# A change to a kernel

A Trainium2 kernel in raw Bass. Each change is traced through the code before it is run; then its result is given, and at the end why.

## The kernel

This version passes the check below. Parts that the changes do not touch are left out, as marked.

~~~python
from contextlib import ExitStack
import concourse.bass as bass
from concourse import mybir
ALU = mybir.AluOpType
ACT = mybir.ActivationFunctionType
AX = mybir.AxisListType
F32 = mybir.dt.float32
F32R = mybir.dt.float32r
U32 = mybir.dt.uint32
P = 128
EPS = 1e-5
PSUM_BANK = 512
# ... lines 13 to 22 left out
    def run(self, emit, *tickets, signal=None, by=1):
        self.wait(*tickets)
        self.steps.append(("do", emit, signal, by))
        if signal is None:
            return None
        self.semaphore(signal)
        self.counts[signal] = self.counts.get(signal, 0) + by
        return signal, self.counts[signal]
# ... lines 31 to 38 left out
def flamingo_two_layers(nc, a, out):
    x_dram, ctx_dram = a["x"], a["ctx_1024"]
    NSEQ, SEQ, D = x_dram.shape
    _, NKEY, _ = ctx_dram.shape
    INNER0 = a["L0_xattn_Wq"].shape[1]
    NEXP, _, TWOH0 = a["L0_ffn_Wl1"].shape
    HID1 = a["L1_ffn_w1"].shape[2]
    DK0, DK1 = 64, 8
    NH0, NH1 = INNER0 // DK0, D // DK1
    GS = 4
    NG = NSEQ // GS
    GT = GS * SEQ
    GK = GS * NKEY
    CTX_ROWS = NSEQ * NKEY
    CTX_BLOCKS = (CTX_ROWS + P - 1) // P
    ROW1 = 32
    UH = 8
    V1_WINDOW = 12
    assert SEQ == P and D == P and GT == PSUM_BANK and NH0 == UH and NH1 == 2 * UH
    assert TWOH0 == 4 * P and HID1 == 2 * P and NEXP == 8
    with ExitStack() as stack:
        def sbuf(name, shape, dt=F32):
            return stack.enter_context(nc.sbuf_tensor(name, shape, dt))
        semaphores = {}
        def semaphore(name):
            if name not in semaphores:
                semaphores[name] = stack.enter_context(nc.semaphore(name))
# ... lines 66 to 72 left out
        def load(lane, dst, src, name, scattered=False):
            return lane.run(lambda e: e.dma_start(dst, src, allow_slow_non_contiguous=scattered),
                            signal="in_" + name, by=16)
        x_res = sbuf("x_res", [P, NSEQ, D])
        ident = sbuf("ident", [P, P])
        iota8 = sbuf("iota8", [P, NEXP])
        head_mask = sbuf("head_mask", [P, 4])
        gates_raw = sbuf("gates_raw", [P, 4])
        gates = sbuf("gates", [P, 4])
# ... lines 82 to 96 stand in the diff
        bo = [sbuf("bo0", [P, D]), sbuf("bo1", [P, D])]
        up_h = sbuf("up_h", [P, NEXP, TWOH0], F32R)
        up_l = sbuf("up_l", [P, NEXP, TWOH0], F32R)
        down = [sbuf("down0", [P, NEXP, 2, D]), sbuf("down1", [P, NEXP, 2, D])]
        up_bias = sbuf("up_bias", [P, NEXP, 4])
        down_bias = sbuf("down_bias", [P, GS, D])
        router = [sbuf(f"router{l}", [P, NEXP]) for l in (0, 1)]
        router_h = [sbuf(f"router{l}_h", [P, NEXP], F32R) for l in (0, 1)]
        router_l = [sbuf(f"router{l}_l", [P, NEXP], F32R) for l in (0, 1)]
        router_b = sbuf("router_b", [P, NEXP])
        select_b = sbuf("select_b", [P, NEXP])
        stats = sbuf("stats", [P, 2, GS, 6])
        mean_var = sbuf("mean_var", [P, 2, GS, 2])
        rstd = sbuf("rstd", [P, 2, GS])
# ... lines 111 to 124 stand in the diff
        top_idx = sbuf("top_idx", [P, 2, GS, 8], U32)
        top_idf = sbuf("top_idf", [P, 2, GS, 2])
        hot1 = sbuf("hot1", [P, 2, GS, NEXP])
        hot2 = sbuf("hot2", [P, 2, GS, NEXP])
# ... lines 129 to 131 left out
        lead_w = sbuf("lead_w", [P, 2, GS])
        ew = sbuf("ew", [P, 2, GS, 32])
        ew_t = sbuf("ew_t", [P, 2, P])
# ... lines 135 to 143 stand in the diff
        k1_diag = sbuf("k1_diag", [P, 2, 2, GS, 4, NKEY], F32R)
        banks = stack.enter_context(nc.psum_tensor("banks", [P, PSUM_BANKS, PSUM_BANK], F32))
        def past(tickets, n, *rest, first=None):
            return first if n < 0 else tickets[(n, *rest) if rest else n]
        def split_weight(lane, name, stage, hi, lo, *after):
            th = lane.run(lambda e: e.tensor_copy(hi, stage), *after, signal=name + "_hi")
            return lane.run(lambda e: e.tensor_tensor(lo, stage, hi.bitcast(F32), ALU.subtract), th,
                            signal=name + "_lo")
        raw = [view[:, i, j, :] for view in (acted, hidden) for i in (0, 1) for j in (0, 1)]
# ... lines 153 to 159 stand in the diff
        t_ctx_full = load(act, ctx_stage[:, 0:full_blocks, :],
                          ctx_flat[0:full_blocks * P, :].rearrange("(n p) d -> p n d", p=P), "ctx")
        tail = CTX_ROWS - full_blocks * P
# ... lines 163 to 182 stand in the diff
        t_ident0 = pool.run(lambda e: e.memset(ident[:, :], 0.0), signal="ident")
        t_ident = pool.run(lambda e: e.affine_select(
            out=ident[:, :], in_=ident[:, :], compare_op=ALU.not_equal, fill=1.0, base=0,
            pattern=[[-1, P]], channel_multiplier=1), t_ident0, signal="ident")
        t_mhalf = pool.run(lambda e: e.memset(minus_half[:, :], -0.5), signal="constants")
# ... lines 188 to 195 stand in the diff
            q = head_mask[ROW1 * i:ROW1 * (i + 1), :]
            t_q = pool.run(lambda e, q=q: e.affine_select(
                out=q, in_=q, compare_op=ALU.is_ge, fill=0.0, base=0, pattern=[[-DK1, 4]], channel_multiplier=1),
                t_mask, signal="head_mask_part")
            t_mask_last = pool.run(lambda e, q=q: e.affine_select(
                out=q, in_=q, compare_op=ALU.is_ge, fill=0.0, base=DK1 - 1, pattern=[[DK1, 4]],
                channel_multiplier=-1), t_q, signal="head_mask_part")
        t_mask = t_mask_last
        t_const = pool.run(lambda e: e.memset(ew[:, :, :, :], 0.0), t_mask, signal="constants")
# ... lines 205 to 211 stand in the diff
                                                          ALU.mult), t_g0, t_bo[l], signal="bo_gated")
                  for l in (0, 1)]
        GEN = (6, 7)
        gen_free = {6: None, 7: None}
        gen_turn = [0]
        def gen_bank():
            n = GEN[gen_turn[0] % 2]
            gen_turn[0] += 1
            return n, gen_free[n]
        t_ctx_t = []
        for first in range(0, CTX_BLOCKS, 4):
            n, free = gen_bank()
            last = min(first + 4, CTX_BLOCKS)
            for j in range(first, last):
                rows = min(P, CTX_ROWS - j * P)
                t = pe.run(lambda e, j=j, rows=rows, n=n, first=first: e.transpose(
                    banks[:, n, (j - first) * P:(j - first) * P + rows], ctx_stage[0:rows, j, :],
                    ident[0:rows, 0:rows]), free, t_ident, t_ctx_full, t_ctx_tail,
                    signal="ctx_transposed" if j == last - 1 else None)
            c0, c1 = first * P, min(last * P, CTX_ROWS)
            th = act.run(lambda e, n=n, c0=c0, c1=c1: e.activation(ctx_th[:, c0:c1], banks[:, n, 0:c1 - c0],
                                                                   ACT.Copy), t, signal="ctx_th")
            tl = dve.run(lambda e, n=n, c0=c0, c1=c1: e.tensor_tensor(
                ctx_tl[:, c0:c1], banks[:, n, 0:c1 - c0], ctx_th[:, c0:c1].bitcast(F32), ALU.subtract), th,
                signal="ctx_tl")
            gen_free[n] = tl
            t_ctx_t.append(tl)
        t_ctx_all_transposed = t
# ... lines 240 to 252 stand in the diff
        def load_experts(layer, after):
            width = TWOH0 if layer == 0 else HID1
            src_up = a["L0_ffn_Wl1"] if layer == 0 else a["L1_ffn_w1"]
            src_down = a["L0_ffn_Wl2"] if layer == 0 else a["L1_ffn_w2"]
            t_small["down", layer] = load(sync, down[layer][:, :, :, :],
                                          src_down.rearrange("e (t p) d -> p e t d", p=P), f"down{layer}")
            src_router = a["L0_ffn_Wr"] if layer == 0 else a["L1_ffn_router_w"]
            t_r = load(sync, router[layer][:, :], src_router.rearrange("n d -> d n"), f"router{layer}",
                       scattered=True)
            t_small["router", layer] = split_weight(pool, f"router{layer}", router[layer][:, :],
                                                    router_h[layer][:, :], router_l[layer][:, :], t_r)
            if layer == 0:
                load(sync, up_bias[:, :, :], a["L0_ffn_bl1"].rearrange("e (t p) -> p e t", p=P), "moe_bias",
                     scattered=True)
                for i in range(4):
                    sync.wait(t_db_zero)
                    load(sync, down_bias[32 * i:32 * i + NEXP, i, :], a["L0_ffn_bl2"], "moe_bias")
                load(sync, router_b[:, :], a["L0_ffn_br"].partition_broadcast(P), "moe_bias")
                t_small["bias"] = load(sync, select_b[:, :], a["L0_ffn_biases_N"].partition_broadcast(P),
                                       "moe_bias")
            for e8 in range(NEXP):
                slot = e8 % 2
                stage = up_raw[:, slot, 0:width]
                first_after = up_raw_free.get(slot)
                t_in = sync.run(lambda e, stage=stage, e8=e8: e.dma_start(stage, src_up[e8]), first_after,
                                *(after if e8 == 0 else ()), signal=f"in_up_slot{slot}", by=16)
                t_up[layer, e8] = split_weight(pool, "up_split", stage, up_h[:, e8, 0:width],
                                               up_l[:, e8, 0:width], t_in, *(after if e8 == 0 else ()))
                up_raw_free[slot] = t_up[layer, e8]
        x_ready = {b: t_x[b // GS] for b in range(NSEQ)}
        x_read = {b: None for b in range(NSEQ)}
        xt_done = {0: None, 1: None}
        xt_ready = {}
        norm_turn = [0]
        def layernorm_group(g):
# ... lines 288 to 290 left out
            for j, b in enumerate(seqs):
                t_stats = dve.run(lambda e, b=b, j=j: e.bn_stats(stats[:, s, j, :], x_res[:, b, :]), x_ready[b],
# ... lines 293 to 296 left out
            t_eps = pool.run(lambda e: e.tensor_scalar(rstd[:, s, :], mean_var[:, s, :, 1], EPS, None, ALU.add),
# ... lines 298 to 302 left out
        def normalize(g, s):
            for j in range(GS):
                b = g * GS + j
                t = dve.run(lambda e, b=b, j=j: e.tensor_scalar(
                    x_norm[:, s, j, :], x_res[:, b, :], mean_var[:, s, j, 0:1], rstd[:, s, j:j + 1],
                    ALU.subtract, ALU.mult), norm_ready[s], ln_free[s], x_ready[b], signal="ln_out")
                x_read[b] = t
            norm_ready[s] = t
        def transpose_norm(s):
            t_norm = norm_ready[s]
            n, free = gen_bank()
            for j in range(GS):
                t = pe.run(lambda e, j=j: e.transpose(banks[:, n, j * P:(j + 1) * P], x_norm[:, s, j, :],
                                                      ident[:, :]), t_norm, free, t_ident,
                           signal="ln_transposed" if j == GS - 1 else None)
            ln_free[s] = t
            t_h = act.run(lambda e: e.activation(xt_h[:, s, :], banks[:, n, :], ACT.Copy), t, xt_done[s],
                          signal="xt_h")
            t_l = dve.run(lambda e: e.tensor_tensor(xt_l[:, s, :], banks[:, n, :], xt_h[:, s, :].bitcast(F32),
                                                    ALU.subtract), t_h, xt_done[s], signal="xt_l")
            gen_free[n] = t_l
            xt_ready[s] = (t_h, t_l)
        norm_ready = {}
        ln_free = {0: None, 1: None}
        def three_pass(outp, wh, wl, xh, xl, tickets, signal):
            pe.run(lambda e: e.matmul(outp, wh, xh, start=True, stop=False), *tickets)
            pe.run(lambda e: e.matmul(outp, wl, xh, start=False, stop=False))
            return pe.run(lambda e: e.matmul(outp, wh, xl, start=False, stop=True), signal=signal)
        S_BANK = (0, 1)
        PT_BANK = (2, 3)
        O_BANK = (4, 5)
        def attention(layer, state):
# ... lines 335 to 345 stand in the diff
            units = [(b, h) for b in range(NSEQ) for h in range(HALVES)]
            q_ready, k_ready, v_ready = {}, {}, {}
            scores_done = {}
            pv_done, prob_t_read = {}, {}
            sub_done, exp_done, pt_done, pt_copied, norm_done, ot_ready, y_done = {}, {}, {}, {}, {}, {}, {}
# ... lines 351 to 425 stand in the diff
                g, j = b // GS, b % GS
# ... lines 427 to 438 stand in the diff
                        row = ROW1 * (2 * half + k)
                        t = pe.run(lambda e, q_part=q_part, k_part=k_part, k=k, row=row: e.matmul(
                            banks[:, S_BANK[k], 0:4 * NKEY], q1_t[row:row + ROW1, g % 2, q_part, tok],
                            k1_diag[row:row + ROW1, g % 2, k_part, j, :, :].rearrange("p h n -> p (h n)"),
                            start=(q_part, k_part) == (0, 0), stop=q_part == 1, tile_position=(row, 0)),
                            q_ready[g], k_ready[g], free, signal="scores" if i == 5 else None)
                scores_done[u] = t
                s_view = banks[:, S_BANK[0]:S_BANK[1] + 1, 0:4 * NKEY].rearrange("p k (s n) -> p k s n", n=NKEY)
                m_view = row_max[:, u % 2, :].rearrange("p (k s) -> p k s", k=2)
                p_view = prob[:, u % 2, :, :].rearrange("p (k s) n -> p k s n", k=2)
                t = dve.run(lambda e: e.tensor_reduce(m_view, s_view, AX.X, ALU.max), t, signal="row_max")
                t = dve.run(lambda e: e.tensor_tensor(
                    p_view, s_view, m_view.unsqueeze(3).to_broadcast([P, 2, 4, NKEY]), ALU.subtract), t,
                    past(pt_done, u - 2), signal="shifted")
# ... lines 453 to 458 stand in the diff
                        t = pe.run(lambda e, k=k, place=place: e.transpose(
                            banks[0:NKEY, PT_BANK[k], place * SEQ:(place + 1) * SEQ],
                            prob[:, u % 2, 4 * k + place, :], ident[:, :]),
# ... lines 462 to 546 stand in the diff
                    yield
                per = GS * HALVES
                U = len(units)
                pending = []
                for u in range(U + 4):
                    if u < U:
                        b, half = units[u]
                        if u % per == 0 and b // GS + 1 < NG:
                            pending = list(prepare(b // GS + 1))
# ... lines 556 to 573 stand in the diff
                state["pt_free"] = (pt_copied[U - 1, 0], pt_copied[U - 1, 1])
                state["o_free"] = norm_done[NSEQ - 1]
            return steps()
        UP_BANK = (0, 1, 2, 3)
        Y_BANK = (4, 5)
        def moe(layer, banks_free):
# ... lines 580 to 582 left out
            gate = gates[:, 2 + layer:3 + layer]
# ... lines 584 to 586 left out
            slot_of = {}
# ... lines 588 to 590 left out
            def route(g):
                s = slot_of[g]
                n, free = gen_bank()
                for j in range(GS):
                    th, tl = xt_h[:, s, j * P:(j + 1) * P], xt_l[:, s, j * P:(j + 1) * P]
                    t = three_pass(banks[:, n, j * NEXP:(j + 1) * NEXP], th, tl, router_h[layer][:, :],
                                   router_l[layer][:, :], (free, *xt_ready[s], t_small["router", layer]), "router")
                sc, rk = scores[:, s, :, :], ranked[:, s, :, :]
                lg = banks[:, n, 0:GS * NEXP].rearrange("p (j e) -> p j e", e=NEXP)
                old = past(acc_done, g - 2)
                if layer == 0:
                    bias3 = lambda v: v[:, :].unsqueeze(1).to_broadcast([P, GS, NEXP])
                    t = dve.run(lambda e: e.tensor_tensor(sc, lg, bias3(router_b), ALU.add), t, t_small["bias"], old,
                                signal="route")
                    gen_free[n] = t
                    t = dve.run(lambda e: e.tensor_tensor(rk, sc, bias3(select_b), ALU.add), t, signal="route")
                else:
                    t = dve.run(lambda e: e.tensor_copy(sc, lg), t, old, signal="route")
                    gen_free[n] = t
# ... lines 610 to 640 left out
            def down_biases(g):
                s = slot_of[g]
                n, free = gen_bank()
# ... lines 644 to 648 left out
                m, free = gen_bank()
# ... lines 650 to 758 left out
        state = {"q_free": t_ctx_all_transposed, "s_free": None, "pt_free": (None, None), "o_free": None}
# ... lines 760 to 765 left out
        free = att(0)
        m0, m0_free = moe(0, free)
        drive(m0)
        free, up_read = m0_free()
        pe.wait(*free)
        state.update(s_free=None, pt_free=(None, None), o_free=None)
        load_experts(1, (up_read,))
        free = att(1)
# ... lines 774 to 814 left out
~~~

## The check

Each version is built for the chip and then run in the instruction-level simulator with its race detector on. The run must end, and the outputs must be finite and agree with the reference within bounds. A version can fail by a data race, a semaphore race, a deadlock, NaN or inf, wrong values, a read of memory that it has not written, or a refusal by the build. The simulator fills memory that was never written with NaN and refuses most reads of bytes that still belong to an earlier tile. The race detector takes semaphore waits and drains, with what follows from them, as order. Queue order serves between TensorE's matmuls and transposes, except in the row-tile case below; on another engine it does not order a compute instruction's write after an earlier compute instruction's read, whatever the distance. It also counts as data races, when nothing orders them, two engines on one PSUM bank and 32-partition quadrant, reads included; two matmuls from different row tiles of one tiling mode into one bank and quadrant; and two Pool instructions in which different Q7 cores both read or both write the same 16 partitions, the cores being counted from each operand's start partition. A wait on an engine's compute instruction covers its earlier compute instructions. Most reads of SBUF or PSUM bytes last written under another tensor's name are refused, padding included.

## Change 1, to the kernel above

~~~diff
--- before.py
+++ after.py
@@ -82,15 +82,14 @@
         minus_half = sbuf("minus_half", [P, GS])
         ctx_th = sbuf("ctx_th", [P, CTX_ROWS], F32R)
         ctx_tl = sbuf("ctx_tl", [P, CTX_ROWS], F32R)
-        BLOCKS = (INNER0 // P, 1)
-        wq_h = [sbuf(f"wq{l}_h", [P, BLOCKS[l], P], F32R) for l in (0, 1)]
-        wq_l = [sbuf(f"wq{l}_l", [P, BLOCKS[l], P], F32R) for l in (0, 1)]
-        wk_h = [sbuf(f"wk{l}_h", [P, BLOCKS[l], P], F32R) for l in (0, 1)]
-        wk_l = [sbuf(f"wk{l}_l", [P, BLOCKS[l], P], F32R) for l in (0, 1)]
-        wv0_h = sbuf("wv0_h", [P, INNER0], F32R)
-        wv0_l = sbuf("wv0_l", [P, INNER0], F32R)
+        wqk_h = sbuf("wqk_h", [P, NH0, D], F32R)
+        wqk_l = sbuf("wqk_l", [P, NH0, D], F32R)
+        wvo_h = sbuf("wvo_h", [P, NH0, D], F32R)
+        wvo_l = sbuf("wvo_l", [P, NH0, D], F32R)
+        wq1_h, wq1_l = sbuf("wq1_h", [P, D], F32R), sbuf("wq1_l", [P, D], F32R)
+        wk1_h, wk1_l = sbuf("wk1_h", [P, D], F32R), sbuf("wk1_l", [P, D], F32R)
         wv1 = sbuf("wv1", [P, D])
-        wo = [sbuf("wo0", [P, 4, D]), sbuf("wo1", [P, 1, D])]
+        wo1 = sbuf("wo1", [P, D])
         bq1 = sbuf("bq1", [P, 1])
         bk1 = sbuf("bk1", [P, 1])
         bv1 = sbuf("bv1", [NKEY, D])
@@ -111,14 +110,15 @@
         x_norm = sbuf("x_norm", [P, 2, GS, D])
         xt_h = sbuf("xt_h", [P, 2, GT], F32R)
         xt_l = sbuf("xt_l", [P, 2, GT], F32R)
-        v0 = sbuf("v0", [NKEY, 2, NH0, DK0 + 1])
+        vo0 = sbuf("vo0", [NKEY, 2, NH0, D])
         v1 = sbuf("v1", [NKEY, 2, NH1 + V1_WINDOW - 1, DK1 + 1])
         prob = sbuf("prob", [P, 2, UH, NKEY])
         prob_t = sbuf("prob_t", [NKEY, 2, UH, SEQ])
         row_max = sbuf("row_max", [P, 2, UH])
         inv_sum = sbuf("inv_sum", [P, 2, NH1])
-        o_sb = sbuf("o_sb", [P, 2, INNER0])
-        o_t = sbuf("o_t", [P, 2, 4, SEQ])
+        row_sum = sbuf("row_sum", [P, 2, UH])
+        o_sb = sbuf("o_sb", [P, 2, D])
+        o_t = sbuf("o_t", [P, 2, SEQ])
         scores = sbuf("scores", [P, 2, GS, NEXP])
         ranked = sbuf("ranked", [P, 2, GS, NEXP])
         top_val = sbuf("top_val", [P, 2, GS, 8])
@@ -135,9 +135,10 @@
         acted = sbuf("acted", [P, 2, 2, GT])
         hidden = sbuf("hidden", [P, 2, 2, GT])
         up_raw = sbuf("up_raw", [P, 2, TWOH0])
+        with nc.sbuf_tensor("ctx_raw", [P, 2 * GS * NH0 * NKEY + CTX_BLOCKS * D], F32) as ctx_raw:
+            ctx_stage = ctx_raw[:, 2 * GS * NH0 * NKEY:].rearrange("p (n d) -> p n d", d=D)
         layer0_only = ExitStack()
-        q0_t = layer0_only.enter_context(nc.sbuf_tensor("q0_t", [P, 2, 4, GT], F32))
-        k0_diag = layer0_only.enter_context(nc.sbuf_tensor("k0_diag", [P, 2, 4, GS, 2, NKEY], F32))
+        k0_t = layer0_only.enter_context(nc.sbuf_tensor("k0_t", [P, 2, 2, GS, NH0, NKEY], F32R))
         layer0_only.close()
         q1_t = sbuf("q1_t", [P, 2, 2, GT], F32R)
         k1_t = sbuf("k1_t", [P, 2, 2, GK], F32R)
@@ -153,7 +154,6 @@
         t_ctx = []
         ctx_flat = ctx_dram.rearrange("b k d -> (b k) d")
         full_blocks = CTX_ROWS // P
-        ctx_stage = q0_t[:, :, :, :].rearrange("p a b c -> p (a b c)").rearrange("p (n d) -> p n d", d=D)
         t_x = []
         xg = x_dram.rearrange("b p d -> p b d")
         t_x.append(load(sync, x_res[:, 0:GS, :], xg[:, 0:GS, :], "x0"))
@@ -163,20 +163,21 @@
         t_ctx_tail = load(act, ctx_stage[0:tail, full_blocks, :], ctx_flat[full_blocks * P:, :], "ctx_tail")
         raw_w = {}
         t_raw = {}
-        for slot, (name, src) in enumerate((("wq0", a["L0_xattn_Wq"]), ("wk0", a["L0_xattn_Wk"]),
+        for slot, (name, src) in enumerate((("wk0", a["L0_xattn_Wk"]), ("wq0", a["L0_xattn_Wq"]),
                                             ("wv0", a["L0_xattn_Wv"]))):
             raw_w[name] = raw[slot]
             t_raw[name] = load(sync, raw_w[name], src, name)
+        raw_w["wo0"] = raw[3].rearrange("p (t n) -> p t n", n=D)
+        t_raw["wo0"] = load(sync, raw_w["wo0"], a["L0_xattn_Wo"].rearrange("(t p) n -> p t n", p=P), "wo0")
         t_gates_x = load(sync, gates_raw[:, 0:2], a["g_xattn"].partition_broadcast(P), "g_xattn")
         t_gates_f = load(sync, gates_raw[:, 2:4], a["g_ffn"].partition_broadcast(P), "g_ffn")
         t_bo = [load(sync, bo[l][:, :], a[f"L{l}_xattn_bo"].partition_broadcast(P), f"bo{l}") for l in (0, 1)]
-        t_wo = [load(sync, wo[l][:, :, :], a[f"L{l}_xattn_Wo"].rearrange("(t p) n -> p t n", p=P), f"wo{l}")
-                for l in (0, 1)]
+        t_wo1 = load(sync, wo1[:, :], a["L1_xattn_Wo"], "wo1")
         for g in range(1, NG):
             t_x.append(load(sync, x_res[:, g * GS:(g + 1) * GS, :], xg[:, g * GS:(g + 1) * GS, :], f"x{g}"))
-        for slot, name in ((3, "Wq"), (4, "Wk")):
+        for place, name in enumerate(("Wq", "Wk")):
             key = name.lower() + "1"
-            raw_w[key] = raw[slot][:, 0:D]
+            raw_w[key] = raw[4][:, place * D:(place + 1) * D]
             t_raw[key] = load(sync, raw_w[key], a[f"L1_xattn_{name}"], key)
         t_wv1 = load(sync, wv1[:, :], a["L1_xattn_Wv"], "wv1")
         t_bv1 = load(sync, bv1[:, :], a["L1_xattn_bv"].partition_broadcast(NKEY), "bv1")
@@ -188,8 +189,7 @@
         t_const = t_mhalf
         for e8 in range(NEXP):
             t_const = pool.run(lambda e, e8=e8: e.memset(iota8[:, e8:e8 + 1], float(e8)), signal="constants")
-        for t in (v0[:, :, :, DK0:], v1[:, :, :, :]):
-            t_const = pool.run(lambda e, t=t: e.memset(t, 1.0), signal="constants")
+        t_const = pool.run(lambda e: e.memset(v1[:, :, :, :], 1.0), signal="constants")
         hm = head_mask[:, :]
         t_mask = pool.run(lambda e: e.memset(hm, 1.0), signal="head_mask")
         for i in range(4):
@@ -205,7 +205,6 @@
         load(sync, bq1[:, :], a["L1_xattn_bq"].rearrange("(p o) -> p o", o=1), "bqk1", scattered=True)
         t_bqk1 = load(sync, bk1[:, :], a["L1_xattn_bk"].rearrange("(p o) -> p o", o=1), "bqk1", scattered=True)
         t_db_zero = pool.run(lambda e: e.memset(down_bias[:, :, :], 0.0), signal="constants")
-        t_k0_zero = pool.run(lambda e: e.memset(k0_diag[:, :, :, :, :, :], 0.0), signal="k0_zero")
         t_g0 = act.run(lambda e: e.activation(gates[:, :], gates_raw[:, :], ACT.Tanh), t_gates_x, t_gates_f,
                        signal="gates")
         t_bo_g = [pool.run(lambda e, l=l: e.tensor_scalar(bo[l][:, :], bo[l][:, :], gates[:, l:l + 1], None,
@@ -240,13 +239,44 @@
         def ctx_ready(row_end):
             return t_ctx_t[min((row_end - 1) // (4 * P), len(t_ctx_t) - 1)]
         t_w = {}
-        for name, hi, lo, lane in (("wq0", wq_h[0], wq_l[0], pool), ("wk0", wk_h[0], wk_l[0], dve)):
-            t_w[name] = split_weight(lane, name, raw_w[name].rearrange("p (a b) -> p a b", a=4),
-                                     hi[:, :, :], lo[:, :, :], t_raw[name])
-        t_w["wv0"] = split_weight(dve, "wv0", raw_w["wv0"], wv0_h[:, :], wv0_l[:, :], t_raw["wv0"])
+        w_t = {}
+        for slot, name in ((5, "wk0"), (6, "wq0"), (7, "wv0")):
+            n, free = gen_bank()
+            w_t[name] = raw[slot]
+            for blk in range(INNER0 // P):
+                t = pe.run(lambda e, n=n, name=name, blk=blk: e.transpose(
+                    banks[:, n, blk * P:(blk + 1) * P], raw_w[name][:, blk * P:(blk + 1) * P], ident[:, :]),
+                    t_raw[name], t_ident, free, signal="weight_transposed")
+            if name == "wk0":
+                t = act.run(lambda e, n=n, name=name: e.activation(w_t[name], banks[:, n, :], ACT.Copy), t,
+                            signal="weight_t_" + name)
+            else:
+                t = dve.run(lambda e, n=n, name=name: e.tensor_copy(w_t[name], banks[:, n, :]), t,
+                            signal="weight_t_" + name)
+            gen_free[n] = t
+            t_w[name] = t
+        def head_products(name, left, right, hi, lo, *after):
+            for k in (0, 1):
+                n, free = gen_bank()
+                rows = slice(DK0 * k, DK0 * (k + 1))
+                for blk in range(NH0 // 2):
+                    t = pe.run(lambda e, n=n, blk=blk, rows=rows: e.matmul(
+                        banks[:, n, blk * D:(blk + 1) * D], left(rows, blk), right(rows, blk),
+                        start=True, stop=True, tile_position=(rows.start, 0)), free, *after,
+                        signal=name + "_product")
+                src = banks[:, n, :].rearrange("p (h d) -> p h d", d=D)
+                mine = lambda v, k=k: v[:, k:NH0:2, :]
+                t = act.run(lambda e, src=src, mine=mine: e.activation(mine(hi), src, ACT.Copy), t,
+                            signal=name + "_hi")
+                t_w[name] = gen_free[n] = dve.run(lambda e, src=src, mine=mine: e.tensor_tensor(
+                    mine(lo), src, mine(hi).bitcast(F32), ALU.subtract), t, signal=name + "_lo")
+        block_of = lambda v: (lambda rows, blk: v[rows, blk * P:(blk + 1) * P])
+        head_products("wqk", block_of(w_t["wk0"]), block_of(w_t["wq0"]), wqk_h, wqk_l, t_w["wq0"], t_w["wk0"])
+        head_products("wvo", block_of(w_t["wv0"]), lambda rows, blk: raw_w["wo0"][rows, blk, :], wvo_h, wvo_l,
+                      t_w["wv0"], t_raw["wo0"])
         def split_layer1_attention_weights():
-            for name, hi, lo in (("wq1", wq_h[1], wq_l[1]), ("wk1", wk_h[1], wk_l[1])):
-                t_w[name] = split_weight(pool, name, raw_w[name], hi[:, 0, :], lo[:, 0, :], t_raw[name])
+            for name, hi, lo in (("wq1", wq1_h, wq1_l), ("wk1", wk1_h, wk1_l)):
+                t_w[name] = split_weight(pool, name, raw_w[name], hi[:, :], lo[:, :], t_raw[name])
         up_raw_free = {}
         t_up = {}
         t_small = {}
@@ -335,11 +365,8 @@
             DK = (DK0, DK1)[layer]
             NH = (NH0, NH1)[layer]
             DV1 = DK + 1
-            window = (1, V1_WINDOW)[layer]
             HALVES = NH // UH
-            v_sb = (v0, v1)[layer]
             SCALE = float(DK) ** -0.5
-            nblk_o = (4, 1)[layer]
             def heads(half):
                 for slot in range(UH):
                     yield slot, UH * half + slot, slot // 4, slot % 4
@@ -351,75 +378,79 @@
             ot_read = {}
             last_unit = lambda b: b * HALVES + HALVES - 1
             slot_of = {}
-            def q_block(g, blk):
+            def q_task(g):
                 s = slot_of[g]
                 n, free = gen_bank()
                 old = past(scores_done, last_unit(g * GS - GS - 1) if g >= 2 else -1, first=state["q_free"])
-                t = three_pass(banks[:, n, :], wq_h[layer][:, blk, :], wq_l[layer][:, blk, :],
-                               xt_h[:, s, :], xt_l[:, s, :], (free, *xt_ready[s], t_w[f"wq{layer}"]), "q_proj")
-                if blk == nblk_o - 1:
-                    xt_done[s] = t
-                if layer == 0:
-                    t = act.run(lambda e: e.activation(q0_t[:, g % 2, blk, :], banks[:, n, :], ACT.Copy), t, old,
-                                signal="q_t")
-                else:
-                    t = act.run(lambda e: e.activation(q1_t[:, g % 2, 0, :], banks[:, n, :], ACT.Identity,
-                                                       bias=bq1[:, 0:1]), t, old, t_bqk1, signal="q_t")
-                    t = dve.run(lambda e: e.scalar_tensor_tensor(
-                        q1_t[:, g % 2, 1, :], banks[:, n, :], bq1[:, 0:1], q1_t[:, g % 2, 0, :].bitcast(F32),
-                        ALU.add, ALU.subtract), t, old, t_bqk1, signal="q_tl")
+                t = three_pass(banks[:, n, :], wq1_h[:, :], wq1_l[:, :], xt_h[:, s, :], xt_l[:, s, :],
+                               (free, *xt_ready[s], t_w["wq1"]), "q_proj")
+                xt_done[s] = t
+                t = act.run(lambda e: e.activation(q1_t[:, g % 2, 0, :], banks[:, n, :], ACT.Identity,
+                                                   bias=bq1[:, 0:1]), t, old, t_bqk1, signal="q_t")
+                t = dve.run(lambda e: e.scalar_tensor_tensor(
+                    q1_t[:, g % 2, 1, :], banks[:, n, :], bq1[:, 0:1], q1_t[:, g % 2, 0, :].bitcast(F32),
+                    ALU.add, ALU.subtract), t, old, t_bqk1, signal="q_tl")
                 gen_free[n] = t
                 q_ready[g] = t
-            def k_block(g, blk):
+            def k0_task(g, head):
                 c0 = g * GK
                 n, free = gen_bank()
-                t = three_pass(banks[:, n, 0:GK], wk_h[layer][:, blk, :], wk_l[layer][:, blk, :],
+                old = past(scores_done, last_unit(g * GS - GS - 1) if g >= 2 else -1,
+                           first=None if g == 0 else state["q_free"])
+                t = three_pass(banks[:, n, 0:GK], wqk_h[:, head, :], wqk_l[:, head, :],
                                ctx_th[:, c0:c0 + GK], ctx_tl[:, c0:c0 + GK],
-                               (free, ctx_ready(c0 + GK), t_w[f"wk{layer}"]), "k_proj")
-                if layer == 0:
-                    old = past(scores_done, last_unit(g * GS - GS - 1) if g >= 2 else -1, first=t_k0_zero)
-                    for k in (0, 1):
-                        rows = slice(DK0 * k, DK0 * (k + 1))
-                        t = act.run(lambda e, k=k, rows=rows: e.activation(
-                            k0_diag[rows, g % 2, blk, :, k, :],
-                            banks[rows, n, 0:GK].rearrange("p (j n) -> p j n", n=NKEY), ACT.Copy), t if k == 0 else None,
-                            old, signal="k_t")
-                    gen_free[n] = t
-                else:
-                    old = past(k_ready, g - 2, first=state["q_free"])
-                    t = act.run(lambda e: e.activation(k1_t[:, g % 2, 0, :], banks[:, n, 0:GK], ACT.Identity,
-                                                       bias=bk1[:, 0:1]), t, old, t_bqk1, signal="k_t")
-                    t = dve.run(lambda e: e.scalar_tensor_tensor(
-                        k1_t[:, g % 2, 1, :], banks[:, n, 0:GK], bk1[:, 0:1], k1_t[:, g % 2, 0, :].bitcast(F32),
-                        ALU.add, ALU.subtract), t, old, t_bqk1, signal="k_tl")
-                    gen_free[n] = t
-                    parts = k1_t[:, g % 2, :, :].bitcast(F32).rearrange("p c (j n) -> p (c j) n", n=NKEY)
-                    t = pool.run(lambda e: e.tensor_tensor(
-                        k1_diag[:, g % 2, :, :, :, :].rearrange("p c j q n -> p (c j) q n"),
-                        parts.unsqueeze(2).to_broadcast([P, 2 * GS, 4, NKEY]),
-                        head_mask[:, :].unsqueeze(1).unsqueeze(3).to_broadcast([P, 2 * GS, 4, NKEY]), ALU.mult),
-                        t, t_mask, past(scores_done, last_unit(g * GS - GS - 1) if g >= 2 else -1,
-                                        first=state["q_free"]), signal="k1_diag")
+                               (free, ctx_ready(c0 + GK), t_w["wqk"]), "k_proj")
+                hi, lo = k0_t[:, g % 2, 0, :, head, :], k0_t[:, g % 2, 1, :, head, :]
+                k_view = banks[:, n, 0:GK].rearrange("p (j n) -> p j n", n=NKEY)
+                t = act.run(lambda e: e.activation(hi, k_view, ACT.Copy), t, old, signal="k_t")
+                t = dve.run(lambda e: e.tensor_tensor(lo, k_view, hi.bitcast(F32), ALU.subtract), t, old,
+                            signal="k_tl")
+                gen_free[n] = t
+                k_ready[g] = t
+            def k1_task(g):
+                c0 = g * GK
+                n, free = gen_bank()
+                t = three_pass(banks[:, n, 0:GK], wk1_h[:, :], wk1_l[:, :],
+                               ctx_th[:, c0:c0 + GK], ctx_tl[:, c0:c0 + GK],
+                               (free, ctx_ready(c0 + GK), t_w["wk1"]), "k_proj")
+                old = past(k_ready, g - 2, first=state["q_free"])
+                t = act.run(lambda e: e.activation(k1_t[:, g % 2, 0, :], banks[:, n, 0:GK], ACT.Identity,
+                                                   bias=bk1[:, 0:1]), t, old, t_bqk1, signal="k_t")
+                t = dve.run(lambda e: e.scalar_tensor_tensor(
+                    k1_t[:, g % 2, 1, :], banks[:, n, 0:GK], bk1[:, 0:1], k1_t[:, g % 2, 0, :].bitcast(F32),
+                    ALU.add, ALU.subtract), t, old, t_bqk1, signal="k_tl")
+                gen_free[n] = t
+                parts = k1_t[:, g % 2, :, :].bitcast(F32).rearrange("p c (j n) -> p (c j) n", n=NKEY)
+                t = pool.run(lambda e: e.tensor_tensor(
+                    k1_diag[:, g % 2, :, :, :, :].rearrange("p c j q n -> p (c j) q n"),
+                    parts.unsqueeze(2).to_broadcast([P, 2 * GS, 4, NKEY]),
+                    head_mask[:, :].unsqueeze(1).unsqueeze(3).to_broadcast([P, 2 * GS, 4, NKEY]), ALU.mult),
+                    t, t_mask, past(scores_done, last_unit(g * GS - GS - 1) if g >= 2 else -1,
+                                    first=state["q_free"]), signal="k1_diag")
                 k_ready[g] = t
             def v_proj(b):
                 c0 = b * NKEY
-                n, free = gen_bank()
                 old = past(pv_done, last_unit(b - 2) if b >= 2 else -1)
                 if layer == 0:
-                    t = three_pass(banks[0:NKEY, n, :], ctx_th[:, c0:c0 + NKEY], ctx_tl[:, c0:c0 + NKEY],
-                                   wv0_h[:, :], wv0_l[:, :], (free, ctx_ready(c0 + NKEY), t_w["wv0"]), "v_proj")
-                    t = dve.run(lambda e: e.tensor_copy(
-                        v0[:, b % 2, :, 0:DK0], banks[0:NKEY, n, :].rearrange("p (h d) -> p h d", d=DK0)),
-                        t, old, signal="v")
+                    for h0 in (0, 4):
+                        n, free = gen_bank()
+                        four = lambda v, h0=h0: v[:, h0:h0 + 4, :].rearrange("p h d -> p (h d)")
+                        t = three_pass(banks[0:NKEY, n, :], ctx_th[:, c0:c0 + NKEY], ctx_tl[:, c0:c0 + NKEY],
+                                       four(wvo_h), four(wvo_l), (free, ctx_ready(c0 + NKEY), t_w["wvo"]),
+                                       "v_proj")
+                        t = act.run(lambda e, n=n, four=four: e.activation(
+                            four(vo0[:, b % 2, :, :]), banks[0:NKEY, n, :], ACT.Copy), t, old, signal="v")
+                        gen_free[n] = t
                 else:
+                    n, free = gen_bank()
                     pe.run(lambda e: e.matmul(banks[0:NKEY, n, 0:D], ctx_th[:, c0:c0 + NKEY].bitcast(F32),
                                               wv1[:, :], start=True, stop=False), free, ctx_ready(c0 + NKEY), t_wv1)
                     t = pe.run(lambda e: e.matmul(banks[0:NKEY, n, 0:D], ctx_tl[:, c0:c0 + NKEY].bitcast(F32),
                                                   wv1[:, :], start=False, stop=True), signal="v_proj")
                     t = dve.run(lambda e: e.tensor_tensor(
                         v1[:, b % 2, 0:NH1, 0:DK1], banks[0:NKEY, n, 0:D].rearrange("p (h d) -> p h d", d=DK1),
-                        bv1[:, :].rearrange("p (h d) -> p h d", d=DK1), ALU.add), t, old, t_bv1, signal="v")
-                gen_free[n] = t
+                        bv1[:, :].rearrange("p (h d) -> p h d", d=DK1), ALU.add), t, old, t_bv1, signal="v1")
+                    gen_free[n] = t
                 v_ready[b] = t
             def score(u):
                 b, half = units[u]
@@ -427,12 +458,15 @@
                 tok = slice(j * SEQ, (j + 1) * SEQ)
                 free = past(sub_done, u - 1, first=state["s_free"])
                 if layer == 0:
-                    for blk in range(4):
-                        c0 = 2 * (blk % 2) * NKEY
-                        t = pe.run(lambda e, blk=blk, c0=c0: e.matmul(
-                            banks[:, S_BANK[blk // 2], c0:c0 + 2 * NKEY], q0_t[:, g % 2, blk, tok],
-                            k0_diag[:, g % 2, blk, j, :, :].rearrange("p h n -> p (h n)"), start=True, stop=True),
-                            q_ready[g], k_ready[g], free, signal="scores" if blk == 3 else None)
+                    s = slot_of[g]
+                    passes = [(xt_h, 0, 0), (xt_h, 0, 1), (xt_h, 1, 0), (xt_h, 1, 1), (xt_l, 0, 0), (xt_l, 0, 1)]
+                    for i, (q, k_part, k) in enumerate(passes):
+                        t = pe.run(lambda e, q=q, k_part=k_part, k=k, i=i: e.matmul(
+                            banks[:, S_BANK[k], 0:4 * NKEY], q[:, s, tok],
+                            k0_t[:, g % 2, k_part, j, 4 * k:4 * k + 4, :].rearrange("p h n -> p (h n)"),
+                            start=i < 2, stop=i >= 4),
+                            *xt_ready[s], k_ready[g], free, signal="scores" if i == 5 else None)
+                    xt_done[s] = t
                 else:
                     passes = [(0, 0, 0), (0, 0, 1), (0, 1, 0), (0, 1, 1), (1, 0, 0), (1, 0, 1)]
                     for i, (q_part, k_part, k) in enumerate(passes):
@@ -453,6 +487,12 @@
                 sub_done[u] = t
                 exp_done[u] = act.run(lambda e: e.activation(prob[:, u % 2, :, :], prob[:, u % 2, :, :], ACT.Exp,
                                                              scale=SCALE), t, signal="exp")
+            def divide(u):
+                pv, sums, inv = prob[:, u % 2, :, :], row_sum[:, u % 2, :], inv_sum[:, u % 2, 0:UH]
+                t = dve.run(lambda e: e.tensor_reduce(sums, pv, AX.X, ALU.add), exp_done[u], signal="row_sum")
+                t = dve.run(lambda e: e.reciprocal(inv, sums), t, past(exp_done, u - 2), signal="inv_sum")
+                exp_done[u] = dve.run(lambda e: e.tensor_tensor(
+                    pv, pv, inv.unsqueeze(2).to_broadcast([P, UH, NKEY]), ALU.mult), t, signal="divided")
             def transpose_prob(u):
                 for k in (0, 1):
                     for place in range(4):
@@ -462,85 +502,76 @@
                             exp_done[u], past(pt_copied, u - 1, k, first=state["pt_free"][k]),
                             signal="prob_transposed" if place == 3 else None)
                     dst = prob_t[:, u % 2, 4 * k:4 * k + 4, :].rearrange("p s n -> p (s n)")
-                    if k == 0 or (layer == 1 and u % 2 == 0):
+                    if k == 0 or (layer == 1 and u % 2 == 0) or (layer == 0 and u % 4 > 0):
                         pt_copied[u, k] = act.run(lambda e, dst=dst, k=k: e.activation(
                             dst, banks[0:NKEY, PT_BANK[k], :], ACT.Copy), t, past(pv_done, u - 2), signal="prob_t_act")
                     else:
                         pt_copied[u, k] = dve.run(lambda e, dst=dst, k=k: e.tensor_copy(
                             dst, banks[0:NKEY, PT_BANK[k], :]), t, past(pv_done, u - 2), signal="prob_t_dve")
                 pt_done[u] = t
-            def weigh_values(u):
+            def weigh_values0(b):
+                n = O_BANK[b % 2]
+                for head in range(NH0):
+                    t = pe.run(lambda e, head=head: e.matmul(
+                        banks[:, n, 0:D], prob_t[:, b % 2, head, :], vo0[:, b % 2, head, :],
+                        start=head == 0, stop=head == NH0 - 1),
+                        pt_copied[b, 0], pt_copied[b, 1], v_ready[b], past(norm_done, b - 2, first=state["o_free"]),
+                        signal="pv" if head == NH0 - 1 else None)
+                pv_done[b] = t
+                add_bias(b)
+                x_ready[b] = norm_done[b] = dve.run(lambda e: e.scalar_tensor_tensor(
+                    x_res[:, b, :], banks[:, n, 0:D], gates[:, 0:1], x_res[:, b, :], ALU.mult, ALU.add), t,
+                    x_ready[b], t_g0, signal="x_attn")
+            def add_bias(b):
+                x_ready[b] = pool.run(lambda e: e.tensor_tensor(x_res[:, b, :], x_res[:, b, :], bo[layer][:, :],
+                                                                ALU.add), x_read[b], t_bo[layer], signal="x_bias")
+            def weigh_values1(u):
                 b, half = units[u]
+                s = b % 2
                 for slot, head, k, place in heads(half):
-                    if layer == 0:
-                        dst = banks[:, O_BANK[k], place * DV1:(place + 1) * DV1]
-                        old = past(norm_done, b - 1, first=state["o_free"])
-                    else:
-                        dst = banks[:, O_BANK[b % 2], head * DV1:(head + V1_WINDOW) * DV1]
-                        old = past(norm_done, b - 2, first=state["o_free"])
-                    t = pe.run(lambda e, dst=dst, slot=slot, head=head: e.matmul(
-                        dst, prob_t[:, u % 2, slot, :],
-                        v_sb[:, b % 2, head:head + window, :].rearrange("p h d -> p (h d)"), start=True, stop=True),
-                        pt_copied[u, 0], pt_copied[u, 1], v_ready[b], old,
+                    t = pe.run(lambda e, slot=slot, head=head: e.matmul(
+                        banks[:, O_BANK[s], head * DV1:(head + V1_WINDOW) * DV1], prob_t[:, u % 2, slot, :],
+                        v1[:, s, head:head + V1_WINDOW, :].rearrange("p h d -> p (h d)"), start=True, stop=True),
+                        pt_copied[u, 0], pt_copied[u, 1], v_ready[b], past(norm_done, b - 2, first=state["o_free"]),
                         signal="pv" if slot == UH - 1 else None)
                 pv_done[u] = t
                 if half < HALVES - 1:
                     return
-                s = b % 2
-                if layer == 0:
-                    o_view = banks[:, O_BANK[0]:O_BANK[1] + 1, 0:4 * DV1].rearrange("p k (s d) -> p k s d", d=DV1)
-                    inv = inv_sum[:, s, 0:UH].rearrange("p (k s) -> p k s", k=2)
-                    dst = o_sb[:, s, :].rearrange("p (k s d) -> p k s d", k=2, d=DK)
-                    t = dve.run(lambda e: e.reciprocal(inv, o_view[:, :, :, DK]), t, signal="inv_sum")
-                    t = dve.run(lambda e: e.tensor_tensor(
-                        dst, o_view[:, :, :, 0:DK], inv.unsqueeze(3).to_broadcast([P, 2, 4, DK]), ALU.mult), t,
-                        past(ot_read, b - 2), signal="o_norm")
-                else:
-                    o_view = banks[:, O_BANK[s], 0:NH * DV1].rearrange("p (h d) -> p h d", d=DV1)
-                    inv = inv_sum[:, s, :]
-                    dst = o_sb[:, s, 0:D].rearrange("p (h d) -> p h d", d=DK)
-                    t = dve.run(lambda e: e.reciprocal(inv, o_view[:, :, DK]), t, signal="inv_sum")
-                    t = dve.run(lambda e: e.tensor_tensor(
-                        dst, o_view[:, :, 0:DK], inv.unsqueeze(2).to_broadcast([P, NH, DK]), ALU.mult), t,
-                        past(ot_read, b - 2), signal="o_norm")
-                norm_done[b] = t
+                o_view = banks[:, O_BANK[s], 0:NH * DV1].rearrange("p (h d) -> p h d", d=DV1)
+                inv = inv_sum[:, s, :]
+                dst = o_sb[:, s, :].rearrange("p (h d) -> p h d", d=DK)
+                t = dve.run(lambda e: e.reciprocal(inv, o_view[:, :, DK]), t, signal="inv_sum")
+                norm_done[b] = dve.run(lambda e: e.tensor_tensor(
+                    dst, o_view[:, :, 0:DK], inv.unsqueeze(2).to_broadcast([P, NH, DK]), ALU.mult), t,
+                    past(ot_read, b - 2), signal="o_norm")
             def transpose_o(b):
                 n, free = gen_bank()
-                for blk in range(nblk_o):
-                    t = pe.run(lambda e, blk=blk: e.transpose(banks[:, n, blk * P:(blk + 1) * P],
-                                                              o_sb[:, b % 2, blk * P:(blk + 1) * P], ident[:, :]),
-                               norm_done[b], free, signal="o_transposed" if blk == nblk_o - 1 else None)
-                ot_read[b] = t
-                t = act.run(lambda e: e.activation(
-                    o_t[:, b % 2, 0:nblk_o, :].rearrange("p s n -> p (s n)"), banks[:, n, 0:nblk_o * P], ACT.Copy),
-                    t, past(y_done, b - 2), signal="o_t")
-                gen_free[n] = t
-                ot_ready[b] = t
-                x_ready[b] = pool.run(lambda e: e.tensor_tensor(x_res[:, b, :], x_res[:, b, :], bo[layer][:, :],
-                                                                ALU.add), x_read[b], t_bo[layer], signal="x_bias")
+                ot_read[b] = t = pe.run(lambda e: e.transpose(banks[:, n, 0:P], o_sb[:, b % 2, :], ident[:, :]),
+                                        norm_done[b], free, signal="o_transposed")
+                ot_ready[b] = gen_free[n] = act.run(lambda e: e.activation(
+                    o_t[:, b % 2, :], banks[:, n, 0:P], ACT.Copy), t, past(y_done, b - 2), signal="o_t")
+                add_bias(b)
             def project_o(b):
                 n, free = gen_bank()
-                for blk in range(nblk_o):
-                    t = pe.run(lambda e, blk=blk: e.matmul(banks[:, n, 0:D], o_t[:, b % 2, blk, :],
-                                                           wo[layer][:, blk, :], start=blk == 0,
-                                                           stop=blk == nblk_o - 1),
-                               ot_ready[b], free, t_wo[layer], signal="y" if blk == nblk_o - 1 else None)
-                y_done[b] = t
-                t = dve.run(lambda e: e.scalar_tensor_tensor(
-                    x_res[:, b, :], banks[:, n, 0:D], gates[:, layer:layer + 1], x_res[:, b, :],
+                y_done[b] = t = pe.run(lambda e: e.matmul(banks[:, n, 0:D], o_t[:, b % 2, :], wo1[:, :], start=True,
+                                                          stop=True), ot_ready[b], free, t_wo1, signal="y")
+                x_ready[b] = gen_free[n] = dve.run(lambda e: e.scalar_tensor_tensor(
+                    x_res[:, b, :], banks[:, n, 0:D], gates[:, 1:2], x_res[:, b, :],
                     ALU.mult, ALU.add), t, x_ready[b], t_g0, signal="x_attn")
-                gen_free[n] = t
-                x_ready[b] = t
             def prepare(g):
                 yield lambda: slot_of.__setitem__(g, layernorm_group(g))
-                for blk in range(nblk_o):
-                    yield lambda blk=blk: k_block(g, blk)
-                    if blk == 0:
-                        yield lambda: normalize(g, slot_of[g])
-                    if blk == min(1, nblk_o - 1):
-                        yield lambda: transpose_norm(slot_of[g])
-                for blk in range(nblk_o):
-                    yield lambda blk=blk: q_block(g, blk)
+                if layer == 0:
+                    for head in range(NH0):
+                        yield lambda head=head: k0_task(g, head)
+                        if head == 0:
+                            yield lambda: normalize(g, slot_of[g])
+                        if head == 1:
+                            yield lambda: transpose_norm(slot_of[g])
+                else:
+                    yield lambda: k1_task(g)
+                    yield lambda: normalize(g, slot_of[g])
+                    yield lambda: transpose_norm(slot_of[g])
+                    yield lambda: q_task(g)
             def steps():
                 for task in prepare(0):
                     task()
@@ -556,18 +587,21 @@
                         score(u)
                         left = per - u % per
                     if 0 <= u - 2 < U:
-                        weigh_values(u - 2)
+                        (weigh_values0 if layer == 0 else weigh_values1)(u - 2)
                     if u < U and half == 0:
                         v_proj(b)
                     if 0 <= u - 1 < U:
                         transpose_prob(u - 1)
+                    if u < U and layer == 0:
+                        divide(u)
                     if u < U:
                         for _ in range(-(-len(pending) // left)):
                             pending.pop(0)()
-                    if u - 3 >= 0 and u - 3 < U and units[u - 3][1] == HALVES - 1:
-                        transpose_o(units[u - 3][0])
-                    if u - 4 >= 0 and units[u - 4][1] == HALVES - 1:
-                        project_o(units[u - 4][0])
+                    if layer == 1:
+                        if u - 3 >= 0 and u - 3 < U and units[u - 3][1] == HALVES - 1:
+                            transpose_o(units[u - 3][0])
+                        if u - 4 >= 0 and units[u - 4][1] == HALVES - 1:
+                            project_o(units[u - 4][0])
                     yield
                 state["q_free"] = scores_done[U - 1]
                 state["s_free"] = sub_done[U - 1]
~~~

### Trace

1. Hunks in order.
 - Weight buffers: `wq_h` to `wv0_l` and `wo` give way to `wqk_*`, `wvo_*`, `wq1_*`, `wk1_*`, `wo1`.
 - `v0` becomes `vo0`; `row_sum` is new; `o_sb` and `o_t` shrink.
 - `ctx_stage` moves into a closed tensor `ctx_raw`; `k0_t` replaces `q0_t` and `k0_diag`.
 - Loads: `wo0` goes to `raw[3]`, Wq and Wk of layer 1 to `raw[4]`. The `v0` and `k0_diag` memsets go.
 - New weight transposes and `head_products` on banks 6 and 7.
 - `q_task`, `k0_task`, `k1_task`, `v_proj`, `score`, `divide`, `transpose_prob`, `weigh_values0/1`, `prepare`, `steps`.

2. Space. The new weights take 4 × 4096 + 4 × 512 + 512 = 18944 bytes per partition. The old ones took 8192 + 2048 + 4096 + 2560 = 16896, so this grows by 2048. `vo0` adds 8192 − 4160 = 4032, `row_sum` adds 64, and `o_sb` with `o_t` gives back 6144. The sum is exactly 0. The reused area was 16384 + 256·NKEY bytes. `ctx_raw` takes 256·NKEY + 512·CTX_BLOCKS, at most that, because the old view held 32 blocks. `k0_t` takes 512·NKEY, larger than the old area only for NKEY above 64. NKEY is not printed, so the total stays unformed.

3. Does `k0_t` overwrite `ctx_stage` while it is still being read? The stage starts 64·NKEY words into `ctx_raw`. `k0_t` has 2·4·8·NKEY = 64·NKEY words per `g % 2`. Slot 0 therefore ends where the stage begins, which justifies `first=None if g == 0`. Slot 1 overlaps, and g=1 waits on `state["q_free"]`, initially `t_ctx_all_transposed`, the last signalled context transpose. For g=2, `last_unit(3)` is the last unit of group 0. Layer 1 tensors over the same bytes wait on `scores_done[U - 1]`. Every byte of `k0_t` that a score reads has been written by then under that name, so the removed memset is not missed.

4. Raw slots. `raw` has eight 512-word views. Slots 0 to 3 hold wk0, wq0, wv0, wo0; slot 4 holds Wq and Wk of layer 1, 128 words each; slots 5 to 7 hold the transposes. `wo0` is 4 × 128 = 512 words. Nothing collides. Later MoE writes follow PE and Pool work that comes after these reads: the layernorm chain passes through Pool, and attention passes through PE.

5. Products, first trip. wk0 is transposed into a generic bank, block by block, after `t_raw`, `t_ident`, `free`. The copy waits for the last block, and the product waits `t_w["wq0"], t_w["wk0"]`. For k=0, rows 0:64, block 0 gives Wk_h·Wq_hᵀ for head 0; block 3 gives head 6. `mine` selects heads 0, 2, 4, 6, then 1, 3, 5, 7. That matches head = 2·blk + k. `wvo` gives Wv_h·Wo_h with the same order. The algebra of `k0_task` is then Wq_h·Wk_hᵀ·ctx, and scores are xᵀ times it, as needed.

6. Do row tiles at 0 and 64 meet in one bank? `gen_bank()` is called once per k, so the two k values take different members of (6, 7). The next use of either bank has `free` from the DVE `_lo`, which itself waits for the ACT `_hi`. The Trainium skill's PSUM page makes different row tiles on one bank the hazard; here the banks differ. Increments of `wqk_product` run 1 to 4 for k=0 and 5 to 8 for k=1; ACT waits for 4, then 8. Could a k=1 increment arrive early? The TensorE page states that matmuls complete in program order, so no. Four single matmuls with `start=True` in disjoint columns lose no data, since only bits are cleared.

7. `score` in layer 0. The six passes put heads 0–3 in bank 0 and 4–7 in bank 1; `start=i < 2` opens each bank once, `stop=i >= 4` closes it. Reads of `xt_h` and `xt_l` now last until scoring ends. Is the slot rewritten too early? `xt_done[s] = t` holds the signalled pass 5. For group g+1, `transpose_norm` writes the slot last scored in group g−1, whose final `xt_done` was set before. Both the ACT and DVE writers wait on it.

8. Pending work: 11 tasks over left = 4, 3, 2, 1 run as 3, 3, 3, 2. All are issued before the next group's first score.

9. `divide`. The reduce writes `row_sum[u % 2]`, which the reciprocal of u−2 read. DVE queue order is not enough for a write after a read. The chain is `exp_done[u]` → shift of u → `past(pt_done, u - 2)` → transposes that waited on "divided" of u−2 → its reciprocal. That closes it. `inv_sum` has an explicit `past(exp_done, u - 2)`, by then the divided ticket. `transpose_prob(u)` is issued one iteration later and takes the replaced ticket, so it cannot read undivided weights.

10. `transpose_prob` switches `prob_t` half 1 between ACT and DVE: u=0 DVE, u=1..3 ACT, u=4 DVE. The earlier writer was read by PE, and `past(pv_done, u - 2)` orders the new one. The semaphores stay separate, `prob_t_act` and `prob_t_dve`.

11. Values. `v_proj(b)` follows `weigh_values0(b-2)` in the same iteration, so `old` exists. Its ACT copies cover heads 0–3 and 4–7; the later ticket covers both. Signal "v" is ACT only, and layer 1 uses "v1" on DVE, so no semaphore mixes engines. `weigh_values0` accumulates eight heads in bank 4 + b%2, waiting `norm_done[b-2]`, the DVE reader of that bank. The last `norm_done` covers the earlier DVE read of the other bank when the MoE takes both.

12. Residual. `add_bias` on Pool waits `x_read[b]`, after which the DVE update waits the new `x_ready[b]`. The gated `bo` was written earlier on Pool; `x_read` depends on the Pool-made `rstd`, later in that queue. The order holds transitively.

13. Removed waits. `t_k0_zero` also implied Pool's earlier constants for ACT; the new ACT writers touch none of those. In layer 1 `v1` gets its ones long before, with Pool results between. Operands: Pool touches no PSUM, VectorE has at most one PSUM tensor input, PSUM writes come from PE, and F32R operands pair with F32R.

14. Deferred lambdas bind `n`, `k`, `src`, `mine`, `four`, `q` and the other names that change in a loop as defaults. Every wait names a ticket already issued, so no cycle arises.

15. Weighing: no fault was found. The riskiest new access is the `k0_t` slot 1 write over `ctx_stage`, closed by `first=None if g == 0 else state["q_free"]`, with the `row_sum` reuse next. What remains open is the unprinted NKEY and the builder's acceptance of the 64-row tiles. The forecast is that the version passes.

Verdict before the run: it passes the check (chance of passing: 82 in 100).

### Result

The version passed the check.

## Why change 1 passed

A near version failed with a data race:

~~~text
PsumBankConflict: PSUM bank conflict (core 0): PE WRITE(banks) and the earlier PE WRITE(banks) both use PSUM bank 6, partitions 0-31, and nothing orders them: the earlier instruction is PE instruction #33 and engine PE is only synchronized with PE instructions through #28. PSUM collision: two Tensor Engine matmuls from different row tiles (stationary operands at SBUF partitions 0 and 64, tiling mode 64x128) write the same PSUM bank quadrant (partitions 0-127 and 0-127) without ordering. The PE array runs different row tiles of one tiling mode concurrently; on trn2 this is NRT error 1004 (PSUM_COLLISION) at 4 or more fp32 columns per matmul and silently wrong sums at 1-2 columns.
[cut]
~~~

From that version to this one (the hunks that bear on the fault; 2 others are left out):

~~~diff
--- before.py
+++ after.py
@@ -257,20 +257,18 @@
             t_w[name] = t
         def head_products(name, left, right, hi, lo, *after):
-            for h0 in range(0, NH0, 4):
+            for k in (0, 1):
                 n, free = gen_bank()
-                for head in range(h0, h0 + 4):
-                    rows = slice(DK0 * (head % 2), DK0 * (head % 2 + 1))
-                    t = pe.run(lambda e, n=n, head=head, rows=rows, h0=h0: e.matmul(
-                        banks[:, n, (head - h0) * D:(head - h0 + 1) * D], left(rows, head // 2),
-                        right(rows, head // 2), start=True, stop=True, tile_position=(rows.start, 0)), free, *after,
+                rows = slice(DK0 * k, DK0 * (k + 1))
+                for blk in range(NH0 // 2):
+                    t = pe.run(lambda e, n=n, blk=blk, rows=rows: e.matmul(
+                        banks[:, n, blk * D:(blk + 1) * D], left(rows, blk), right(rows, blk),
+                        start=True, stop=True, tile_position=(rows.start, 0)), free, *after,
                         signal=name + "_product")
-                pair = lambda v, h0=h0: v[:, h0:h0 + 4, :].rearrange("p h d -> p (h d)")
-                t = act.run(lambda e, n=n, pair=pair: e.activation(pair(hi), banks[:, n, :], ACT.Copy), t,
+                src = banks[:, n, :].rearrange("p (h d) -> p h d", d=D)
+                mine = lambda v, k=k: v[:, k:NH0:2, :]
+                t = act.run(lambda e, src=src, mine=mine: e.activation(mine(hi), src, ACT.Copy), t,
                             signal=name + "_hi")
-                t = dve.run(lambda e, n=n, pair=pair: e.tensor_tensor(pair(lo), banks[:, n, :],
-                                                                      pair(hi).bitcast(F32), ALU.subtract), t,
-                            signal=name + "_lo")
-                gen_free[n] = t
-                t_w[name, h0] = t_w[name, h0 + 1] = t_w[name, h0 + 2] = t_w[name, h0 + 3] = t
+                t_w[name] = gen_free[n] = dve.run(lambda e, src=src, mine=mine: e.tensor_tensor(
+                    mine(lo), src, mine(hi).bitcast(F32), ALU.subtract), t, signal=name + "_lo")
         block_of = lambda v: (lambda rows, blk: v[rows, blk * P:(blk + 1) * P])
         head_products("wqk", block_of(w_t["wk0"]), block_of(w_t["wq0"]), wqk_h, wqk_l, t_w["wq0"], t_w["wk0"])
~~~

The easiest place to break is `head_products`. Each product contracts 64 rows, at row tile 0 for even heads and 64 for odd heads, the start partition of `rows`, which `tile_position=(rows.start, 0)` repeats.

The near version filled one bank with four consecutive heads, `rows = slice(DK0 * (head % 2), DK0 * (head % 2 + 1))`. Row tiles 0 and 64 thus alternated in one bank with no wait between them. The message names this: bank 6, stationary operands at partitions 0 and 64, tiling mode 64x128. It gives only instruction numbers, #33 and "through #28", so it does not name the exact pair of heads.

The passing version loops `for k in (0, 1):`, calls `gen_bank()` once per k and fixes `rows` for that k. All four products in a bank share one row tile. The other tile goes to the other of `GEN = (6, 7)`. A bank's next user waits on its `free` ticket, the DVE `_lo` read, which follows the ACT `_hi` read. `v[:, k:NH0:2, :]` then puts the blocks back in head order.

The deciding rule is in the message and on the PSUM page: different row tiles may not write one bank and quadrant at the same time. The PSUM page reports error 1004, or silently wrong sums at 1-2 columns; no chip run of either version is shown (not run).

The trace in hindsight. The forecast was right. Step 6 decided it: one bank per k keeps row tiles 0 and 64 apart, and `free` guards reuse. The closing step ranked the `k0_t` overlay as riskier, but the near version broke at the row tiles, which step 6 had already closed. 

Recounted and sound: the net 0 bytes of step 2, 64·NKEY words per `k0_t` slot, the 3, 3, 3, 2 task split, and product counts 4 then 8.

Steps 4, 7 and 12 lean partly on left-out lines: the MoE writers, the choice of slot, and the chain from `rstd` to `norm_ready`. The pass settles, for the build and simulator, the two doubts left open: space with the unprinted NKEY, and acceptance of the 64-row tiles.

To carry over. When matmuls of fewer than 128 contraction rows are packed into a shared PSUM bank, list the row tile of each one and check that different row tiles of one tiling mode get different banks or quadrants, or a wait or an explicit drain between them, since TensorE queue order does not serve there.
